# A change to a kernel

A Trainium2 kernel in raw Bass. Each change is traced through the code before it is run; then its result is given, and at the end why.

## The inputs

From the reference program:

~~~python
kernel_name = 'mk_cond_seq_d4_seqx_r8_e497c7'
~~~

The reference program's inputs, by name, type and shape:

~~~text
x: float32 [4, 256, 128]
cond_1024: float32 [4, 128]
mask_BxSxSx11_ik0: int32 [4, 256, 256, 11]
L0_cond_W_mod: float32 [128, 768]
L0_cond_b_mod: float32 [768]
L0_cond_W_qkv: float32 [128, 3072]
L0_cond_W_out: float32 [1024, 128]
L0_cond_b_out: float32 [128]
L0_cond_W1: float32 [128, 512]
L0_cond_b1: float32 [512]
L0_cond_W2: float32 [512, 128]
L0_cond_b2: float32 [128]
L1_cond_W_self: float32 [128, 256]
L1_cond_b_self: float32 [128]
L1_cond_w_bias: float32 [11]
L1_cond_b_bias: float32 []
L1_cond_Wq: float32 [2, 128, 128]
L1_cond_bq: float32 [2, 128]
L1_cond_Wk: float32 [2, 128, 128]
L1_cond_bk: float32 [2, 128]
L1_cond_Wout: float32 [2, 16, 8, 128]
L1_cond_bout: float32 [2, 128]
L2_cond_ln_g: float32 [128]
L2_cond_ln_b: float32 [128]
L2_cond_Wg: float32 [128, 128]
L2_cond_bg: float32 [128]
L2_cond_Wb: float32 [128, 128]
L2_cond_bb: float32 [128]
L2_cond_Wqkv: float32 [384, 128]
L2_cond_bqkv: float32 [384]
L2_cond_Wp: float32 [128, 128]
L2_cond_bp: float32 [128]
L2_cond_W1: float32 [512, 128]
L2_cond_b1: float32 [512]
L2_cond_W2: float32 [128, 512]
L2_cond_b2: float32 [128]
L3_cond_Wqkv: float32 [128, 384]
L3_cond_Wproj: float32 [128, 128]
L3_cond_bproj: float32 [128]
L3_cond_W1: float32 [128, 512]
L3_cond_b1: float32 [512]
L3_cond_W2: float32 [512, 128]
L3_cond_b2: float32 [128]
L3_cond_g1: float32 [128]
L3_cond_be1: float32 [128]
L3_cond_g2: float32 [128]
L3_cond_be2: float32 [128]
L3_cond_Wada: float32 [128, 768]
L3_cond_bada: float32 [768]
~~~

## The kernel

This version passes the check below. Parts that the changes do not touch are left out, as marked.

~~~python
import math
from contextlib import ExitStack
import concourse.bass as bass
from concourse import mybir
ALU = mybir.AluOpType
ACT = mybir.ActivationFunctionType
AX_X = mybir.AxisListType.X
F32 = mybir.dt.float32
BF16 = mybir.dt.bfloat16
I32 = mybir.dt.int32
B, T, D = 4, 256, 128
ROOMS = 2
H_ROOMS = 3
NT = T // 128
H = 16
DH0 = 64
DH = D // H
FF = 512
FC = FF // 128
NG, NL = 20, 11
NEG = -9000000000000000.0
MASKED = -1.0e30
EPS = 1e-5
W0_COLS = dict(mod=6 * D, v=H * DH0, out=8 * D, w1=FF, w2=FF)
W1_COLS = dict(self_v=D, self_q=D, q=2 * D, k=2 * D, out=2 * D)
W2_COLS = dict(gamma=D, beta=D, q=D, k=D, v=D)
W3_COLS = dict(q=D, k=D, v=D, w1=FF, w2=FF, ada=6 * D)
VEC_COLS = dict(mods=14, b_out0=1, b2_0=1, b1_0=4, b_self=1, bq1=2, bk1=2, bout1=2,
                ln_g=1, ln_b=1, bq2=1, bk2=1, bp=1, bproj=1, b2_3=1, b1_3=4, g1=1, be1=1, g2=1, be2=1, cond=4)
def columns(widths):
    at, out = 0, {}
    for name, n in widths.items():
        out[name] = (at, at + n)
        at += n
    return out, at
# ... lines 36 to 39 left out
VEC_AT, VEC_N = columns(VEC_COLS)
(SC0A, SH0A, G0A, GB0A, SC0B, SH0B, G0B, GB0B, SC2, SH2, G2, GB2,
 SC3A, SH3A, G3A, GB3A, SC3B, SH3B, G3B, GB3B) = range(20)
MODS = 20
GH = 4
GROUPS = H // GH
ST_LAG = GH + 2
PV_LAG = ST_LAG + 2
O_LAG = PV_LAG + 1
STEPS = H + O_LAG + 1
PT_RING = 3
EXP_LN_SET = "natural_log_exp_and_others"
GELU_SET = "gelu_and_others"
PARTS = 3
SLOTS = PARTS * PARTS
HEADS_PER_O = {0: 2, 2: 4, 3: 4}
EXP_SCALE = {0: float(DH0) ** -0.5, 2: 1.0, 3: float(DH) ** -0.5}
L1_UNITS = 2 * NT
L1_MASK, L1_MAX, L1_EXP, L1_SUM, L1_WEIGHTS, L1_TURN, L1_COPY, L1_Y, L1_ADD = 1, 2, 3, 4, 4, 5, 6, 7, 8
L1_LAG = L1_ADD
ATTENTIONS = [(layer, b) for layer in (0, 2, 3) for b in range(B)]
HEAVY = [phase for layer, b in ATTENTIONS for phase in ([("gv", b)] if layer == 0 else []) + [("attention", layer, b)]]
def before(layer, b):
    return [("norm", "0a", b)] if layer == 0 else [("norm", f"{layer}a", b), ("qkv", layer, b)]
def after(layer, b):
    return {0: [("norm", "0b", b), ("mlp", 0, b), ("layer1", b)], 2: [("norm", "2b", b)],
            3: [("norm", "3b", b), ("mlp", 3, b)]}[layer]
LIGHT = before(0, 0) + before(0, 1) + [("late mods",)] + [("edges", b) for b in range(B)]
for _n, _a in enumerate(ATTENTIONS):
    LIGHT += before(*ATTENTIONS[_n + ROOMS]) if _n + ROOMS < len(ATTENTIONS) else []
    LIGHT += [("project", *_a)] + after(*_a)
FM_TICK = 5
Y_TICK = 2
TICKS = {"late mods": 2, "norm": FM_TICK + 2, "edges": 8, "gv": H // 2 + 2 * NT + 1, "attention": 2 * STEPS, "project": 2,
         "mlp": Y_TICK + 2, "layer1": 7 + L1_UNITS + L1_LAG + 1, "qkv": 5}
STACK_TICKS = 18
EXTRA_EVERY = 4
U_BASE = {a: H * n for n, a in enumerate(ATTENTIONS)}
G_BASE = {a: GROUPS * n for n, a in enumerate(ATTENTIONS)}
O_BASE = {a: sum(H // HEADS_PER_O[x[0]] for x in ATTENTIONS[:n]) for n, a in enumerate(ATTENTIONS)}
NORMS = [p for p in LIGHT if p[0] == "norm"]
NORMS_TO_H = [p for p in NORMS if p[1] != "2b"]
X_UPDATES = [p for p in LIGHT if p[0] in ("project", "mlp", "layer1") or p[:2] == ("norm", "2b")]
QKVS = [p for p in LIGHT if p[0] == "qkv"]
MLPS = [p for p in LIGHT if p[0] == "mlp"]
def x_before(phase):
    earlier = [p for p in LIGHT[:LIGHT.index(phase)] if p in X_UPDATES and p[-1] == phase[-1]]
    return X_UPDATES.index(earlier[-1]) + 1 if earlier else 0
def x_after(*phase):
    return X_UPDATES.index(phase) + 1
def h_after(name, b):
    return NORMS_TO_H.index(("norm", name, b)) + 1
def mT_step_of(group):
    return GH * (group + 1) + 1
SCORE_TICKS = 2 * H - 1
def schedule():
    order, ticks, ended = [], {}, {}
    step = 0
    def tick(phase):
        order[-1][phase in LIGHT].append(phase)
        ticks[phase] = ticks.get(phase, 0) + 1
        if ticks[phase] == TICKS[phase[0]]:
            ended[phase] = step
    def can_start(phase):
        name, *args = phase
        if name == "gv":
            return ("norm", "0a", *args) in ended
        if name == "attention":
            layer, b = args
            n = ATTENTIONS.index((layer, b))
            if n >= ROOMS and ("project", *ATTENTIONS[n - ROOMS]) not in ended:
                return False
            return ticks.get(("gv", b), 0) >= 2 if layer == 0 else ended.get(("qkv", layer, b), step) + STACK_TICKS <= step
        if name == "project":
            return ("attention", *args) in ended
        if name == "norm" and args[0] == "0a":
            return args[1] < H_ROOMS or ("attention", 0, args[1] - H_ROOMS) in ended
        if name == "qkv":
            return ticks.get(("attention", *ATTENTIONS[ATTENTIONS.index(tuple(args)) - ROOMS]), 0) > SCORE_TICKS
        return True
    while len(ended) < len(HEAVY) + len(LIGHT):
        order.append(([], []))
        last = None
        for phase in HEAVY:
            if phase not in ended and (phase in ticks or (can_start(phase) and (
                    last is None or last[0] == "gv" or ticks.get(last, 0) > SCORE_TICKS))):
                tick(phase)
            last = phase
        extra = step % EXTRA_EVERY == 0 and any(p[:2] == ("attention", 0) for p in order[-1][0])
        for _ in range(2 if extra else 1):
            phase = next((p for p in LIGHT if p not in ended), None)
            if phase and (phase in ticks or can_start(phase)):
                tick(phase)
        step += 1
    return order
def walk(phases, light_first=False):
    going = {}
    for heavy, light in SCHEDULE:
        for phase in light + heavy if light_first else heavy + light:
            if phase not in going:
                name, *args = phase
                going[phase] = phases[name](*args) if name in phases else iter(())
            next(going[phase], None)
def mT_step(i):
    return next((g for g in range(GROUPS) if mT_step_of(g) == i), None)
SCHEDULE = schedule()
def s_plan():
    plan = []
    def gv(b):
        for n in range(H // 2):
            plan.append(("G", n, b))
            yield
        for t in range(NT):
            for name in ("V by act", "V by dve"):
                plan.append((name, t, b))
                yield
    def attention(*a):
        for i in range(STEPS):
            if i < H:
                plan.append(("s", U_BASE[a] + i))
            yield
            if mT_step(i) is not None:
                plan.append(("mT", G_BASE[a] + mT_step(i)))
            yield
    walk(dict(gv=gv, attention=attention))
    return plan
S_PLAN = s_plan()
S_BANK_OF = {key: n % 2 for n, key in enumerate(S_PLAN)}
def o_at(layer, i):
    v, n = i - O_LAG, HEADS_PER_O[layer]
    return v // n if 0 <= v < H and v % n == n - 1 else None
def work_plan():
    plan = []
    def norm(name, b):
        plan.append(("tok", name, b))
        for _ in range(FM_TICK):
            yield
        plan.append(("fm", name, b))
        yield
    def late_mods():
        plan.extend([("mods",), ("qw",)])
        yield
    def project(layer, b):
        plan.append(("proj", layer, b))
        yield
    def mlp(layer, b):
        plan.extend(("ff", layer, c, b) for c in range(2))
        for _ in range(Y_TICK):
            yield
        plan.append(("y", layer, b))
        yield
    def layer1(b):
        plan.append(("nz", b))
        yield
# ... lines 194 to 202 left out
        for i in range(L1_UNITS + L1_LAG):
# ... lines 204 to 209 left out
            yield
    def qkv(layer, b):
        plan.extend([("qk", layer, b), ("v", layer, b)])
        yield
    walk({"late mods": late_mods} | dict(norm=norm, project=project, mlp=mlp, layer1=layer1, qkv=qkv))
    return {key: n for n, key in enumerate(plan)}
WORK = work_plan()
def cond_seq_kernel(nc, x_t, adj, w0, wqk0, w1, w2, w3, wp2, wproj3, vecs, rows, out_t):
    with ExitStack() as ctx:
        def sb(name, shape, dt=F32):
            return ctx.enter_context(nc.sbuf_tensor(name, shape, dt))
        def sem(name):
            return ctx.enter_context(nc.semaphore(name))
# ... lines 223 to 242 left out
        silu = sb("silu", [128, 3, B])
# ... lines 244 to 259 left out
        v0 = room[:, :, :].rearrange("p r (t n) -> p r t n", t=NT)
# ... lines 261 to 298 left out
        psum = ctx.enter_context(nc.psum_tensor("psum", [128, 8, 512], F32))
        S_BANK, ST_BANK, O_BANK, W_BANK = 0, 2, 4, 6
        scratch = nc.dram_tensor("scratch", [ROOMS, PARTS, 2, D, T], BF16).ap()
# ... lines 302 to 310 left out
        act_exp_c = sem("act_exp_c")
        silu_ready = sem("silu_ready")
        setup_step = sem("setup_step")
        mods_full = sem("mods_full")
        a0_full = sem("a0_full")
        a0_free = sem("a0_free")
        def col(at, name, i=0, n=1):
            return vec[:, VEC_AT[name][0] + i:VEC_AT[name][0] + i + n]
        with nc.Block() as block:
            @block.sync
            def _(sp):
                mod0 = slice(*W0_AT["mod"])
                sp.dma_start(vec[:], vecs).then_inc(first_in, 16)
                sp.dma_start(w0s[:, mod0], w0[:, mod0]).then_inc(first_in, 16)
                sp.dma_start(xT[:, 0, :], x_t[0]).then_inc(x_loaded[0], 16)
                sp.dma_start(wqk0s, wqk0).then_inc(wqk_in, 16)
                for b in range(1, B):
                    sp.dma_start(xT[:, b, :], x_t[b]).then_inc(x_loaded[b], 16)
                sp.dma_start(w0s[:, mod0.stop:], w0[:, mod0.stop:]).then_inc(weights_in, 16)
                sp.dma_start(wbias[:], rows[0:1, D:D + NL + 1].broadcast_to([128, NL + 1])).then_inc(weights_in, 16)
                sp.dma_start(w1s[:], w1).then_inc(weights_in, 16)
                sp.dma_start(w2s[:], w2).then_inc(weights_in, 16)
                sp.dma_start(w3s[:], w3).then_inc(weights_in, 16)
                sp.dma_start(bv2[:], rows[0:1, 0:D].broadcast_to([128, D])).then_inc(weights_in, 16)
            @block.gpsimd
            def _(pool):
                done = [0]
                def step(ins):
                    done[0] += 1
                    ins.then_inc(consts_step, 1)
                    pool.wait_ge(consts_step, done[0])
                step(nc.gpsimd.memset(ident[:], 0.0))
                step(nc.gpsimd.affine_select(out=ident[:], in_=ident[:], compare_op=ALU.not_equal, fill=1.0, base=0,
                                             pattern=[[-1, 128]], channel_multiplier=1))
                nc.gpsimd.tensor_copy(identb[:], ident[:]).then_inc(consts, 1)
                nc.gpsimd.memset(zero[:], 0.0)
                nc.gpsimd.memset(eps[:], EPS)
                nc.gpsimd.memset(lnd[:], -0.5 * math.log(D))
                nc.gpsimd.memset(ones[:], 1.0).then_inc(consts, 1)
            @block.scalar
            def _(act):
                act.wait_ge(first_in, 32)
                nc.scalar.activation(silu[:, 0, :], col(0, "cond", 0, B), ACT.Exp, scale=-1.0).then_inc(act_exp_c, 1)
                for n in range(4):
                    act.wait_ge(a0_full, n + 1)
                    nc.scalar.copy(a0[:, 4 * n:4 * n + 4, :], psum[:, n % 2, :]).then_inc(a0_free, 1)
            @block.vector
            def _(dve):
                done = [0]
                def step(ins):
                    done[0] += 1
                    ins.then_inc(setup_step, 1)
                    dve.wait_ge(setup_step, done[0])
                dve.wait_ge(first_in, 32)
                dve.wait_ge(act_exp_c, 1)
                step(nc.vector.tensor_scalar(silu[:, 1, :], silu[:, 0, :], 1.0, None, ALU.add))
                step(nc.vector.reciprocal(silu[:, 2, :], silu[:, 1, :]))
                nc.vector.tensor_tensor(silu[:, 0, :], silu[:, 2, :], col(0, "cond", 0, B), ALU.mult).then_inc(silu_ready, 1)
                dve.wait_ge(mods_full, 1)
                step(nc.vector.tensor_tensor(raw[:, 0:6, :], psum[:, 2, 0:6 * B].rearrange("p (c b) -> p c b", b=B),
                                             col(0, "mods", 0, 6).unsqueeze(2).broadcast_to([128, 6, B]), ALU.add))
                def block_mods(base, sc, sh, gate, bias):
                    nc.vector.tensor_scalar(mods_all[:, base, :], raw[:, sc, :], 1.0, None, ALU.add)
                    nc.vector.tensor_copy(mods_all[:, base + 1, :], raw[:, sh, :])
                    nc.vector.tensor_copy(mods_all[:, base + 2, :], raw[:, gate, :])
                    step(nc.vector.tensor_scalar(mods_all[:, base + 3, :], raw[:, gate, :], bias, None, ALU.mult))
                block_mods(SC0A, 1, 0, 2, col(0, "b_out0"))
                block_mods(SC0B, 4, 3, 5, col(0, "b2_0"))
                nc.vector.tensor_scalar(bq1s[:], col(0, "bq1", 0, 2), float(DH) ** -0.5, None, ALU.mult)
                nc.vector.tensor_tensor(bout1[:], col(0, "bout1", 0), col(0, "bout1", 1), ALU.add)
            @block.tensor
            def _(pe):
                pe.wait_ge(first_in, 32)
                pe.wait_ge(silu_ready, 1)
                for c in range(6):
                    at = W0_AT["mod"][0] + D * c
                    mm = nc.tensor.matmul(psum[:, 2, B * c:B * c + B], w0s[:, at:at + D], silu[:, 0, :],
                                          start=True, stop=True)
                mm.then_inc(mods_full, 1)
                pe.wait_ge(wqk_in, 16)
                for n in range(4):
                    if n >= 2:
                        pe.wait_ge(a0_free, n - 1)
                    for h in range(4 * n, 4 * n + 4):
                        mm = nc.tensor.matmul(psum[:, n % 2, D * (h % 4):D * (h % 4) + D], wqk0s[:, 0, h, :],
                                              wqk0s[:, 1, h, :], start=True, stop=True)
                    mm.then_inc(a0_full, 1)
# ... lines 398 to 415 left out
        v_by_act = sem("v_by_act")
        v_by_dve = sem("v_by_dve")
        vpad_ready = sem("vpad_ready")
        part1_ready = sem("part1_ready")
# ... lines 420 to 457 left out
        def slot(key):
            return WORK[key] % 2
        def bank(key):
            return psum[:, W_BANK + slot(key), :]
        def wait_full(eng, key):
            eng.wait_ge(work_full[slot(key)], WORK[key] // 2 + 1)
        read_by = {}
        in_order = list(WORK)
        def wait_free(pe, key):
            if WORK[key] >= 2:
                signal, value = read_by[in_order[WORK[key] - 2]]
                pe.wait_ge(signal, value)
        def s_bank(*key):
            return psum[:, S_BANK + S_BANK_OF[key], :]
        def wait_s_bank_free(pe, *key):
            at = S_PLAN.index(key)
            if at >= 2:
                kind, n, *b = S_PLAN[at - 2]
                reader, of_batch = {"s": (max_done, 0), "mT": (mT_ready, 0), "G": (g_ready, H // 2),
                                    "V by act": (v_by_act, NT), "V by dve": (v_by_dve, NT)}[kind]
                pe.wait_ge(reader, n + 1 + (of_batch * b[0] if b else 0))
        def mod(i, b):
            return mods_all[:, i, b:b + 1]
        with nc.Block() as block:
            @block.sync
            def _(sp):
                for b in range(B):
                    if b >= ROOMS:
                        sp.wait_ge(cond_step, 7 * (b - ROOMS) + 4)
                    for n in range(NT):
                        nodes = slice(n * 128, (n + 1) * 128)
                        sp.dma_start(adj_s[:, b % ROOMS, 0, n, :].rearrange("p (m l) -> p m l", l=NL),
                                     adj[b, nodes, 0:NG, :]).then_inc(adj_loaded[b], 16)
                        sp.dma_start(adj_s[:, b % ROOMS, 1, n, :].rearrange("p (m l) -> p m l", l=NL),
                                     adj[b, 0:NG, nodes, :].rearrange("m p l -> p m l")).then_inc(adj_loaded[b], 16)
                sp.wait_ge(pads_zero, 2)
                for src, dst in ((wp2, wpad[2]), (wproj3, wpad[3])):
                    by_j = src.rearrange("(g j d) n -> j d g n", g=4, j=4)
                    for j in range(4):
                        sp.dma_start(dst[32 * j:32 * j + DH, :, :], by_j[j]).then_inc(pads_in, 16)
                for a, (_, layer, b) in enumerate(QKVS):
                    r = b % ROOMS
                    if a >= ROOMS:
                        sp.wait_ge(stack_ready, 16 * 2 * SLOTS * (a - ROOMS + 1))
                    for p in range(PARTS):
                        sp.wait_ge((part1_ready, part2_ready, part3_ready)[p], (2, 1, 1)[p] * (a + 1))
                        sp.dma_start(scratch[r, p].rearrange("s f t -> f s t"), parts[:, r, p]
                                     ).then_inc(part_in_dram[p], 16)
                    sp.wait_ge(st_full, U_BASE[ATTENTIONS[B + a - ROOMS]] + H)
                    if a < ROOMS:
                        sp.wait_ge(stack_zero, 4 * (a + 1))
                    for p in range(PARTS):
                        sp.wait_ge(part_in_dram[p], 16 * (a + 1))
                        for s in range(2):
                            by_head = scratch[r, p, s].rearrange("(h d) t -> d h t", d=DH)
                            for o in range(PARTS):
                                n = PARTS * p + o if s == 0 else PARTS * o + p
                                sp.dma_start(stacks[DH * n:DH * n + DH, r, s], by_head).then_inc(stack_ready, 16)
                for b in range(B):
                    sp.wait_ge(x_ready, x_after("mlp", 3, b))
                    sp.dma_start(out_t[b], xT[:, b, :]).then_inc(out_stored, 16)
                sp.wait_ge(out_stored, 16 * B)
            @block.gpsimd
            def _(pool):
                zeros = [0]
                latest = {}
                def attention(layer, b):
                    q0 = 128 if layer == 3 else 0
                    for i in range(STEPS):
                        yield
                        if 0 <= i - ST_LAG < H:
                            u = U_BASE[layer, b] + i - ST_LAG
                            pool.wait_ge(pt_ready, u + 1)
                            if u >= 2:
                                pool.wait_ge(pt_used, u - 1)
                            nc.gpsimd.tensor_tensor(pairsum[:, u % 2, q0:T], pt[:, u % PT_RING, q0:T],
                                                    pt[:, u % PT_RING, T:2 * T - q0], ALU.add
                                                    ).then_inc(pairsum_ready, 1)
                            latest[pairsum_ready] = u + 1
                        n = i - H - ST_LAG
                        if layer == 0 and b >= B - ROOMS and n >= 0:
                            for signal, value in latest.items():
                                pool.wait_ge(signal, value)
                            if n == 0:
                                pool.wait_ge(st_full, U_BASE[layer, b] + H)
                            nc.gpsimd.memset(big[64:128, b % ROOMS, n * H * T // 4:(n + 1) * H * T // 4], 0.0
                                             ).then_inc(stack_zero, 1)
                            zeros[0] += 1
                            pool.wait_ge(stack_zero, zeros[0])
                        yield
                def layer1(b):
                    first = L1_UNITS * b
                    for _ in range(7):
                        yield
                    for tick in range(L1_UNITS + L1_LAG):
# ... lines 553 to 570 left out
                        if 0 <= w < L1_UNITS:
# ... lines 572 to 574 left out
                            nc.gpsimd.tensor_tensor(wgt[:, w % 2, :, 0:NG], aff[:, w],
                                                    arec[:, w, :].unsqueeze(2).broadcast_to([128, H, NG]),
                                                    ALU.mult).then_inc(wgt_ready, 1)
                            latest[wgt_ready] = first + w + 1
                        yield
                def norm(name, b):
                    for _ in range(3):
                        yield
                    gb = {"0a": GB0A, "0b": GB0B, "2a": GB2, "2b": SH2, "3a": GB3A, "3b": GB3B}[name]
                    updates = x_before(("norm", name, b))
                    if updates:
                        pool.wait_ge(x_ready, updates)
                    else:
                        pool.wait_ge(x_loaded[b], 16)
                    nc.gpsimd.tensor_scalar(xb[:, b], xT[:, b], mod(gb, b), None, ALU.add).then_inc(xb_ready, 1)
                    latest[xb_ready] = NORMS.index(("norm", name, b)) + 1
                done = [0]
                def step(ins):
                    done[0] += 1
                    ins.then_inc(more_step, 1)
                    pool.wait_ge(more_step, done[0])
# ... lines 596 to 624 left out
            def _(act):
                def norm(name, b):
                    n = NORMS.index(("norm", name, b))
                    yield
# ... lines 629 to 644 left out
                    read_by[fm] = (h_ready, h_after(name, b))
                def gv(b):
                    act.wait_ge(h_ready, h_after("0a", b))
                    nc.scalar.copy(hTb[:, b % H_ROOMS], hT0[:, b % H_ROOMS]).then_inc(hb_ready, 1)
# ... lines 649 to 653 left out
                    for t in range(NT):
                        if b >= ROOMS:
                            act.wait_ge(pt_used, U_BASE[0, b - ROOMS] + H)
                        act.wait_ge(v_full, 2 * (NT * b + t) + 1)
                        nc.scalar.copy(v0[:, b % ROOMS, t, 0:512], s_bank("V by act", t, b)).then_inc(v_by_act, 1)
                        yield
                        yield
                def attention(layer, b):
                    width = NT * T if layer != 3 else T + 128
                    for i in range(STEPS):
                        yield
                        g = mT_step(i)
                        if g is not None:
                            at = G_BASE[layer, b] + g
                            act.wait_ge(mT_full, at + 1)
                            nc.scalar.copy(mT[:, at % 2, :], s_bank("mT", at)[:, 0:T // 2].bitcast(BF16)
                                           ).then_inc(mT_ready, 1)
                        if 0 <= i - ST_LAG < H:
                            u = U_BASE[layer, b] + i - ST_LAG
                            act.wait_ge(st_full, u + 1)
                            if u >= PT_RING:
                                act.wait_ge(pt_used, u - PT_RING + 1)
                            nc.scalar.activation(pt[:, u % PT_RING, 0:width], psum[:, ST_BANK + u % 2, 0:width],
                                                 ACT.Exp, scale=EXP_SCALE[layer]).then_inc(pt_ready, 1)
                        o = o_at(layer, i)
                        if o is not None:
                            o += O_BASE[layer, b]
                            act.wait_ge(pt_used, U_BASE[layer, b] + i - O_LAG + 1)
                            if o >= 2:
                                act.wait_ge(o_done, o - 1)
                            nc.scalar.activation(rden[:, o % 2, :], psum[:, O_BANK + o % 2, T:2 * T],
                                                 ACT.Ln).then_inc(lnsum_ready, 1)
                            act.wait_ge(lnsum_ready, o + 1)
                            nc.scalar.activation(rden[:, o % 2, :], rden[:, o % 2, :], ACT.Exp, scale=-1.0,
                                                 bias=(lnd if layer == 2 else zero)[:, 0:1]).then_inc(rden_ready, 1)
                        yield
                def mlp(layer, b):
                    yield
                    nc.scalar.preload_act_table_set(GELU_SET)
                    for c in range(FC):
                        key = ("ff", layer, c // 2, b)
                        wait_full(act, key)
                        done = FC * MLPS.index(("mlp", layer, b)) + c + 1
                        nc.scalar.activation(ff[:, c, :], bank(key)[:, (c % 2) * T:(c % 2 + 1) * T], ACT.Gelu,
                                             bias=col(0, "b1_0" if layer == 0 else "b1_3", c)
                                             ).then_inc(ff_ready, 1)
                        read_by[key] = (ff_ready, done)
                    nc.scalar.preload_act_table_set(EXP_LN_SET)
                def layer1(b):
                    first = L1_UNITS * b
                    for _ in range(3):
# ... lines 705 to 719 left out
                    for tick in range(L1_UNITS + L1_LAG):
# ... lines 721 to 732 left out
                        yield
                def qkv(layer, b):
                    a = QKVS.index(("qkv", layer, b))
                    yield
# ... lines 737 to 742 left out
                    for s, name in enumerate("qk"):
                        nc.scalar.activation(parts[:, b % ROOMS, 0, s], bank(key)[:, s * T:(s + 1) * T], ACT.Identity,
                                             bias=col(0, f"b{name}2") if layer == 2 else zero[:, 0:1]
                                             ).then_inc(part1_ready, 1)
                    yield
# ... lines 748 to 750 left out
                nc.scalar.preload_act_table_set(EXP_LN_SET)
                walk(dict(norm=norm, gv=gv, attention=attention, mlp=mlp, layer1=layer1, qkv=qkv), light_first=True)
            @block.vector
            def _(dve):
                xb_at = [0] * B
                def gated(key, b, gate, x_updates):
                    wait_full(dve, key)
                    dve.wait_ge(xb_ready, xb_at[b])
                    nc.vector.scalar_tensor_tensor(out=xT[:, b], in0=bank(key)[:, 0:T], scalar=mod(gate, b),
                                                   in1=xb[:, b], op0=ALU.mult, op1=ALU.add
                                                   ).then_inc(x_ready, 1)
                    read_by[key] = (x_ready, x_updates)
                def norm(name, b):
                    sc = {"0a": SC0A, "0b": SC0B, "2a": SC2, "2b": SC2, "3a": SC3A, "3b": SC3B}[name]
                    n = NORMS.index(("norm", name, b))
                    tok, fm = ("tok", name, b), ("fm", name, b)
                    yield
# ... lines 768 to 778 left out
                    for t in range(NT):
                        nc.vector.tensor_scalar(xn[:, t, :], bank(tok)[:, t * 128:(t + 1) * 128],
                                                mv[:, t, 0:1], rstd[:, t:t + 1], ALU.subtract, ALU.mult
                                                ).then_inc(xn_ready, 1)
                    read_by[tok] = (xn_ready, NT * (n + 1))
                    xb_at[b] = n + 1
                    for _ in range(FM_TICK - 2):
                        yield
                    wait_full(dve, fm)
                    if name == "2b":
                        dve.wait_ge(xb_ready, xb_at[b])
                        nc.vector.scalar_tensor_tensor(out=xT[:, b], in0=bank(fm)[:, 0:T], scalar=mod(sc, b),
                                                       in1=xb[:, b], op0=ALU.mult, op1=ALU.add
                                                       ).then_inc(x_ready, 1)
                        read_by[fm] = (x_ready, x_after("norm", "2b", b))
                    yield
                def gv(b):
                    for n in range(H // 2):
                        if b >= ROOMS and n == 0:
                            dve.wait_ge(st_full, U_BASE[0, b - ROOMS] + H)
                        dve.wait_ge(g_full, H // 2 * b + n + 1)
                        nc.vector.tensor_copy(gT[:, b % ROOMS, 2 * n:2 * n + 2], s_bank("G", n, b).rearrange(
                            "p (h t) -> p h t", h=2)).then_inc(g_ready, 1)
                        yield
                    for t in range(NT):
                        yield
                        if b >= ROOMS:
                            dve.wait_ge(pt_used, U_BASE[0, b - ROOMS] + H)
                        dve.wait_ge(v_full, 2 * (NT * b + t) + 2)
                        nc.vector.tensor_copy(v0[:, b % ROOMS, t, 512:1024], s_bank("V by dve", t, b)).then_inc(v_by_dve, 1)
                        yield
                def attention(layer, b):
                    for i in range(STEPS):
                        if i < H:
                            u = U_BASE[layer, b] + i
                            at = G_BASE[layer, b] + i // GH
                            g, j = at % 2, i % GH
                            bk = s_bank("s", u)
                            dve.wait_ge(s_full, u + 1)
                            if layer == 3:
                                nc.vector.tensor_reduce(negm[:, g, 0, j:j + 1], bk[:, 0:128], AX_X, ALU.max,
                                                        negate=True)
                                ins = nc.vector.tensor_reduce(negm[:, g, 1, j:j + 1], bk[:, 128:384], AX_X,
                                                              ALU.max, negate=True)
                            else:
                                ins = nc.vector.tensor_reduce(negm[:, g, :, j], bk.rearrange("p (q k) -> p q k", q=NT),
                                                              AX_X, ALU.max, negate=True)
                            ins.then_inc(max_done, 1)
                            if j == GH - 1:
                                dve.wait_ge(max_done, u + 1)
                                if at >= 2:
                                    dve.wait_ge(mT_full, at - 1)
                                if at == 0:
                                    dve.wait_ge(more_consts, 1)
                                hi, lo = m2[:, g, :, 0:GH], m2[:, g, :, GH:2 * GH]
                                nc.vector.tensor_copy(hi, negm[:, g]).then_inc(negm_hi, 1)
                                dve.wait_ge(negm_hi, at + 1)
                                nc.vector.tensor_tensor(lo, negm[:, g], hi, ALU.subtract).then_inc(m2_ready, 1)
                        yield
                        o = o_at(layer, i - 1)
                        if o is not None:
                            c = o
                            o += O_BASE[layer, b]
                            dve.wait_ge(rden_ready, o + 1)
                            nc.vector.tensor_tensor(oT[:, b % ROOMS, c, :], psum[:, O_BANK + o % 2, 0:T],
                                                    rden[:, o % 2, :], ALU.mult).then_inc(o_done, 1)
                        yield
                def project(layer, b):
                    yield
                    gated(("proj", layer, b), b, {0: G0A, 2: G2, 3: G3A}[layer], x_after("project", layer, b))
                def mlp(layer, b):
                    for _ in range(Y_TICK + 1):
                        yield
                    gated(("y", layer, b), b, {0: G0B, 3: G3B}[layer], x_after("mlp", layer, b))
                def late_mods():
                    yield
                    done = [0]
                    def step(ins):
                        done[0] += 1
                        ins.then_inc(late_step, 1)
                        dve.wait_ge(late_step, done[0])
                    wait_full(dve, ("mods",))
                    step(nc.vector.tensor_tensor(raw[:, 6:14, :], bank(("mods",))[:, 0:8 * B].rearrange(
                        "p (c b) -> p c b", b=B), col(0, "mods", 6, 8).unsqueeze(2).broadcast_to([128, 8, B]), ALU.add))
                    read_by["mods",] = (late_step, 1)
                    def mod4(i):
                        return mods_all[:, i, :]
                    for base, sc, sh, gate, bias in ((SC3A, 7, 6, 8, "bproj"), (SC3B, 10, 9, 11, "b2_3")):
                        nc.vector.tensor_scalar(mod4(base), raw[:, sc, :], 1.0, None, ALU.add)
                        nc.vector.tensor_copy(mod4(base + 1), raw[:, sh, :])
                        nc.vector.tensor_copy(mod4(base + 2), raw[:, gate, :])
                        step(nc.vector.tensor_scalar(mod4(base + 3), raw[:, gate, :], col(0, bias), None, ALU.mult))
                    for sc, gain, be in ((SC3A, "g1", "be1"), (SC3B, "g2", "be2")):
                        step(nc.vector.scalar_tensor_tensor(out=mod4(sc + 1), in0=mod4(sc), scalar=col(0, be),
                                                            in1=mod4(sc + 1), op0=ALU.mult, op1=ALU.add))
                        step(nc.vector.tensor_scalar(mod4(sc), mod4(sc), col(0, gain), None, ALU.mult))
                    nc.vector.tensor_scalar(mod4(SC2), raw[:, 12, :], col(0, "ln_g"), None, ALU.mult)
                    nc.vector.scalar_tensor_tensor(out=mod4(SH2), in0=raw[:, 12, :], scalar=col(0, "ln_b"),
                                                   in1=raw[:, 13, :], op0=ALU.mult, op1=ALU.add)
                    step(nc.vector.memset(mod4(G2), 1.0))
                    step(nc.vector.tensor_scalar(mod4(GB2), mod4(G2), col(0, "bp"), None, ALU.mult))
                    wait_full(dve, ("qw",))
                    step(nc.vector.tensor_copy(qw_all[:], bank(("qw",))[0:1, 0:B * D]))
                    read_by["qw",] = (late_step, done[0])
                def edges(b):
                    adj_m = [adj_s[:, b % ROOMS, d].rearrange("p i (m l) -> p (i m) l", l=NL) for d in range(2)]
                    wb = wbias[:, 0:NL].unsqueeze(1).broadcast_to([128, NT * NG, NL])
# ... lines 886 to 889 left out
                    for d in range(2):
                        yield
                        nc.vector.tensor_tensor(adj_w[:, d], adj_m[d], wb, ALU.mult).then_inc(adjw_ready, 1)
                    for d in range(2):
                        yield
# ... lines 895 to 900 left out
                    dve.wait_ge(cond_step, 7 * b + 4)
                    nc.vector.tensor_scalar(keep1[:, b], cond1[:], 0.0, None, ALU.is_gt).then_inc(cond_step, 1)
                    dve.wait_ge(cond_step, 7 * b + 5)
                    nc.vector.tensor_scalar(cond1[:], keep1[:, b], 1.0, -NEG, ALU.subtract, ALU.mult
# ... lines 905 to 909 left out
                    yield
                def layer1(b):
                    first = L1_UNITS * b
                    yield
# ... lines 914 to 937 left out
                    for d in range(2):
                        src = bank(("v1", b))[:, d * D:(d + 1) * D].unsqueeze(1)
                        nc.vector.tensor_tensor(vbd[:, d], src.broadcast_to([128, 4, D]), mask2[:], ALU.mult
                                                ).then_inc(vbd_ready, 1)
                    read_by["v1", b] = (vbd_ready, 2 * (b + 1))
                    yield
                    for tick in range(L1_UNITS + L1_LAG):
                        w = tick - L1_ADD
                        if 0 <= w < L1_UNITS:
# ... lines 947 to 956 left out
                        if 0 <= i < L1_UNITS:
# ... lines 958 to 960 left out
                            nc.vector.tensor_tensor(aff[:, i], bank(("s1", i, b))[:, 0:H * NG].rearrange(
                                "p (h m) -> p h m", h=H), keep, ALU.mult).then_inc(aff_masked, 1)
                            read_by["s1", i, b] = (aff_masked, first + i + 1)
                        w = tick - L1_MAX
# ... lines 965 to 975 left out
                    nc.vector.scalar_tensor_tensor(out=xT[:, b], in0=sfb[:], scalar=0.0, in1=xT[:, b],
                                                   op0=ALU.max, op1=ALU.add).then_inc(x_ready, 1)
                def qkv(layer, b):
                    a = QKVS.index(("qkv", layer, b))
                    qk, v = ("qk", layer, b), ("v", layer, b)
                    yield
                    yield
                    dve.wait_ge(part1_ready, 2 * (a + 1))
                    for s, name in enumerate("qk"):
                        nc.vector.scalar_tensor_tensor(out=rest[:, b % ROOMS, s], in0=bank(qk)[:, s * T:(s + 1) * T],
                                                       scalar=col(0, f"b{name}2") if layer == 2 else zero[:, 0:1],
                                                       in1=parts[:, b % ROOMS, 0, s], op0=ALU.add, op1=ALU.subtract
                                                       ).then_inc(rest_ready, 1)
                    read_by[qk] = (rest_ready, 2 * (a + 1))
                    wait_full(dve, v)
                    vroom = a % H_ROOMS
                    if a >= H_ROOMS:
                        dve.wait_ge(pt_used, U_BASE[ATTENTIONS[B + a - H_ROOMS]] + H)
                    for t in range(NT):
                        src = bank(v)[:, t * D:(t + 1) * D].rearrange("p (h d) -> p h d", h=H)
                        if layer == 2:
                            ins = nc.vector.tensor_tensor(vpad[:, vroom, t, :, 0:DH], src,
                                                          bv2[:, :].rearrange("p (h d) -> p h d", h=H), ALU.add)
                        else:
                            ins = nc.vector.tensor_copy(vpad[:, vroom, t, :, 0:DH], src)
                        ins.then_inc(vpad_ready, 1)
                    read_by[v] = (vpad_ready, NT * (a + 1))
                    yield
                    yield
                    dve.wait_ge(part2_ready, a + 1)
                    nc.vector.tensor_tensor(parts[:, b % ROOMS, 2], rest[:, b % ROOMS], parts[:, b % ROOMS, 1], ALU.subtract
                                            ).then_inc(part3_ready, 1)
                walk({"late mods": late_mods} | dict(norm=norm, gv=gv, attention=attention, project=project, mlp=mlp, edges=edges,
                          layer1=layer1, qkv=qkv), light_first=True)
            @block.tensor
            def _(pe):
                def done(ins, key):
                    ins.then_inc(work_full[slot(key)], 1)
                def norm(name, b):
                    n = NORMS.index(("norm", name, b))
                    if x_before(("norm", name, b)):
                        pe.wait_ge(x_ready, x_before(("norm", name, b)))
                    else:
                        pe.wait_ge(x_loaded[b], 16)
                    key = ("tok", name, b)
                    wait_free(pe, key)
                    for t in range(NT):
                        ins = nc.tensor.transpose(bank(key)[:, t * 128:(t + 1) * 128], xT[:, b, t * 128:(t + 1) * 128],
                                                  ident[:])
                    done(ins, key)
                    for _ in range(FM_TICK):
                        yield
                    key = ("fm", name, b)
                    wait_free(pe, key)
                    pe.wait_ge(xn_ready, NT * (n + 1))
                    for t in range(NT):
                        ins = nc.tensor.transpose(bank(key)[:, t * 128:(t + 1) * 128], xn[:, t, :], ident[:])
                    done(ins, key)
                    yield
                def gv(b):
                    pe.wait_ge(h_ready, h_after("0a", b))
                    for n in range(H // 2):
                        wait_s_bank_free(pe, "G", n, b)
                        for h in (2 * n, 2 * n + 1):
                            ins = nc.tensor.matmul(s_bank("G", n, b)[:, (h % 2) * T:(h % 2 + 1) * T], a0[:, h, :],
                                                   hT0[:, b % H_ROOMS], start=True, stop=True)
                        ins.then_inc(g_full, 1)
                        yield
                    pe.wait_ge(weights_in, 16 * 6)
                    for t in range(NT):
                        for n, key in enumerate((("V by act", t, b), ("V by dve", t, b))):
                            wait_s_bank_free(pe, *key)
                            at = W0_AT["v"][0] + 512 * n
                            nc.tensor.matmul(s_bank(*key), hT0[:, b % H_ROOMS, t * 128:(t + 1) * 128],
                                             w0s[:, at:at + 512], start=True, stop=True).then_inc(v_full, 1)
                            yield
                def attention(layer, b):
                    hpo = HEADS_PER_O[layer]
                    if layer != 0:
                        a = QKVS.index(("qkv", layer, b))
                        vroom = a % H_ROOMS
                    g_base, u_base, o_base = G_BASE[layer, b], U_BASE[layer, b], O_BASE[layer, b]
                    def scores(h):
                        u = u_base + h
                        bk = s_bank("s", u)
                        wait_s_bank_free(pe, "s", u)
                        keys = hTb[:, b % H_ROOMS] if layer == 0 else stacks[:, b % ROOMS, 1, h]
# ... lines 1063 to 1077 left out
                    def shift_rows(g):
                        wait_s_bank_free(pe, "mT", g_base + g)
                        pe.wait_ge(m2_ready, g_base + g + 1)
                        dst = s_bank("mT", g_base + g)[:, 0:T // 2].bitcast(BF16)
                        for q in range(NT):
                            ins = nc.tensor.transpose(dst[:, q * 128:(q + 1) * 128], m2[:, (g_base + g) % 2, q, :],
                                                      identb[:])
                        ins.then_inc(mT_full, 1)
# ... lines 1086 to 1111 left out
                    def values(h):
# ... lines 1113 to 1117 left out
                        if h == 0 and layer == 0:
                            pe.wait_ge(v_by_act, NT * (b + 1))
                            pe.wait_ge(v_by_dve, NT * (b + 1))
                        if h == 0 and layer != 0:
                            pe.wait_ge(vpad_ready, NT * (a + 1))
# ... lines 1123 to 1141 left out
                    for i in range(STEPS):
# ... lines 1143 to 1151 left out
                        yield
                def late_mods():
                    cond = col(0, "cond", 0, B)
                    pe.wait_ge(weights_in, 16 * 6)
# ... lines 1156 to 1168 left out
                    yield
                def project(layer, b):
                    chunks = H // HEADS_PER_O[layer]
                    key = ("proj", layer, b)
# ... lines 1173 to 1182 left out
                    yield
                def mlp(layer, b):
                    ws, at = (w0s, W0_AT) if layer == 0 else (w3s, W3_AT)
                    pe.wait_ge(h_ready, h_after("0b" if layer == 0 else "3b", b))
# ... lines 1187 to 1198 left out
                    for c in range(FC):
                        pe.wait_ge(ff_ready, FC * MLPS.index(("mlp", layer, b)) + c + 1)
                        ins = nc.tensor.matmul(bank(key)[:, 0:T], ws[:, at["w2"][0] + c * 128:at["w2"][0] + (c + 1) * 128],
                                               ff[:, c, :], start=(c == 0), stop=(c == FC - 1))
                    done(ins, key)
                    yield
                def layer1(b):
                    first = L1_UNITS * b
                    def w1(name, d=0):
                        at = W1_AT[name][0] + d * D
                        return w1s[:, at:at + D]
                    pe.wait_ge(x_ready, x_after("mlp", 0, b))
                    wait_free(pe, ("nz", b))
                    done(nc.tensor.matmul(bank(("nz", b))[0:1, 0:T], ones[:, 0:1], xT[:, b], start=True, stop=True),
# ... lines 1213 to 1244 left out
                    yield
                    for i in range(L1_UNITS + L1_LAG):
                        w = i - L1_Y
                        if 0 <= w < L1_UNITS:
# ... lines 1249 to 1267 left out
                        w = i - L1_TURN
                        if 0 <= w < L1_UNITS:
                            key = ("wT", w, b)
                            wait_free(pe, key)
                            pe.wait_ge(wgt_ready, first + w + 1)
                            for c in range(4):
                                ins = nc.tensor.transpose(bank(key)[:, c * 128:(c + 1) * 128],
                                                          wgt[:, w % 2, 4 * c:4 * c + 4, :].rearrange(
                                                              "p h m -> p (h m)"), ident[:])
                            done(ins, key)
                        yield
                def qkv(layer, b):
                    ws, at = (w2s, W2_AT) if layer == 2 else (w3s, W3_AT)
                    pe.wait_ge(h_ready, h_after(f"{layer}a", b))
                    key = ("qk", layer, b)
                    wait_free(pe, key)
                    for s, name in enumerate("qk"):
                        ins = nc.tensor.matmul(bank(key)[:, s * T:(s + 1) * T], ws[:, at[name][0]:at[name][1]], hL[:],
                                               start=True, stop=True)
                    done(ins, key)
                    key = ("v", layer, b)
                    wait_free(pe, key)
                    for t in range(NT):
                        ins = nc.tensor.matmul(bank(key)[:, t * D:(t + 1) * D], hL[:, t * 128:(t + 1) * 128],
                                               ws[:, at["v"][0]:at["v"][1]], start=True, stop=True)
                    done(ins, key)
                    yield
                walk({"late mods": late_mods} | dict(norm=norm, gv=gv, attention=attention, project=project, mlp=mlp, layer1=layer1, qkv=qkv))
def kernel(**inputs):
    import numpy as np
    import concourse.bacc as bacc
    from concourse.bass_utils import run_bass_kernel_spmd
    a = {k: np.asarray(v) for k, v in inputs.items()}
    def pack(*blocks):
        return np.ascontiguousarray(np.concatenate(blocks, axis=1))
    def heads_out(w):
        c = w.shape[0] // 128
        return w.reshape(c, 128, w.shape[1]).transpose(1, 0, 2).reshape(128, c * w.shape[1])
    def vcols(*vectors):
        return [v.reshape(-1, 128).T for v in vectors]
    qkv0 = a["L0_cond_W_qkv"]
    hd = H * DH0
    wqk0 = np.stack([qkv0[:, 0:hd].T.reshape(H, DH0, D), qkv0[:, hd:2 * hd].T.reshape(H, DH0, D)])
    w2qkv = a["L2_cond_Wqkv"].reshape(D, 3, D)
    b2qkv = a["L2_cond_bqkv"].reshape(D, 3)
    self_t = a["L1_cond_W_self"].T
    mod2 = pack(*vcols(a["L0_cond_b_mod"], a["L3_cond_bada"], a["L2_cond_bg"], a["L2_cond_bb"]))
    arrays = {
        "x_t": a["x"].transpose(0, 2, 1),
        "adj": a["mask_BxSxSx11_ik0"],
        "w0": pack(a["L0_cond_W_mod"], qkv0[:, 2 * hd:], heads_out(a["L0_cond_W_out"]), a["L0_cond_W1"],
                   heads_out(a["L0_cond_W2"])),
        "wqk0": wqk0.transpose(2, 0, 1, 3),
        "w1": pack(self_t[0:D], self_t[D:], *[a["L1_cond_Wq"][d].T for d in range(2)],
                   *[a["L1_cond_Wk"][d].T for d in range(2)],
                   *[a["L1_cond_Wout"][d].reshape(D, D).T for d in range(2)]),
        "w2": pack(a["L2_cond_Wg"].T, a["L2_cond_Wb"].T, *[w2qkv[:, c].T for c in range(3)]),
        "w3": pack(a["L3_cond_Wqkv"], a["L3_cond_W1"], heads_out(a["L3_cond_W2"]), a["L3_cond_Wada"]),
        "wp2": a["L2_cond_Wp"].T,
        "wproj3": a["L3_cond_Wproj"],
        "vecs": pack(mod2, *vcols(
            a["L0_cond_b_out"], a["L0_cond_b2"], a["L0_cond_b1"], a["L1_cond_b_self"], a["L1_cond_bq"], a["L1_cond_bk"],
            a["L1_cond_bout"], a["L2_cond_ln_g"], a["L2_cond_ln_b"], b2qkv[:, 0], b2qkv[:, 1], a["L2_cond_bp"],
            a["L3_cond_bproj"], a["L3_cond_b2"], a["L3_cond_b1"], a["L3_cond_g1"], a["L3_cond_be1"], a["L3_cond_g2"],
            a["L3_cond_be2"], a["cond_1024"])),
        "rows": np.concatenate([b2qkv[:, 2], a["L1_cond_w_bias"], a["L1_cond_b_bias"].reshape(1)]).reshape(1, -1),
    }
    nc = bacc.Bacc("TRN2", target_bir_lowering=False, num_devices=1)
    args = {}
    for name, v in arrays.items():
        arrays[name] = v = np.ascontiguousarray(v)
        args[name] = nc.dram_tensor(name, v.shape, mybir.dt.from_np(v.dtype), kind="ExternalInput").ap()
    out_t = nc.dram_tensor("out_t", (B, D, T), F32, kind="ExternalOutput").ap()
    cond_seq_kernel(nc, out_t=out_t, **args)
    r = run_bass_kernel_spmd(nc, [arrays], core_ids=[0])
    return np.ascontiguousarray(r.results[0]["out_t"].transpose(0, 2, 1))
~~~

## The check

Each version is built for the chip and then run in the instruction-level simulator with its race detector on. The run must end, and the outputs must be finite and agree with the reference within bounds. A version can fail by a data race, a semaphore race, a deadlock, NaN or inf, wrong values, a read of memory that it has not written, or a refusal by the build. The simulator fills memory that was never written with NaN and refuses most reads of bytes that still belong to an earlier tile. The race detector takes semaphore waits and drains, with what follows from them, as order. Queue order serves between TensorE's matmuls and transposes, except in the row-tile case below; on another engine it does not order a compute instruction's write after an earlier compute instruction's read, whatever the distance. It also counts as data races, when nothing orders them, two engines on one PSUM bank and 32-partition quadrant, reads included; two matmuls from different row tiles of one tiling mode into one bank and quadrant; and two Pool instructions in which different Q7 cores both read or both write the same 16 partitions, the cores being counted from each operand's start partition. A wait on an engine's compute instruction covers its earlier compute instructions. Most reads of SBUF or PSUM bytes last written under another tensor's name are refused, padding included.

## Change 1, to the kernel above

~~~diff
--- before.py
+++ after.py
@@ -122,7 +122,7 @@
         last = None
         for phase in HEAVY:
             if phase not in ended and (phase in ticks or (can_start(phase) and (
-                    last is None or last[0] == "gv" or ticks.get(last, 0) > SCORE_TICKS))):
+                    last is None or last[0] == "gv" or ticks.get(last, 0) > SCORE_TICKS + 1))):
                 tick(phase)
             last = phase
         extra = step % EXTRA_EVERY == 0 and any(p[:2] == ("attention", 0) for p in order[-1][0])
~~~

### Trace

1. The only hunk changes one comparison in `schedule()`. A later heavy phase now starts once its predecessor has `ticks > SCORE_TICKS + 1`, so 33 ticks instead of 32. Everything derived from SCHEDULE shifts: S_PLAN and S_BANK_OF (banks 0-1), WORK (banks 6-7), and issue order on ACT, DVE, Pool and PE. No operand shape or semaphore increment is altered.

2. Does `schedule()` still end? An attention has 2*26 = 52 ticks, so 33 is reached. The `qkv` gate keeps its own `> SCORE_TICKS`. The attention gate needs `project` of n-2, which LIGHT lists earlier. The loop terminates.

3. Offsets. Between attentions of layers 2 and 3 the successor now starts at the predecessor's tick index 32 (was 31). In layer 0, `gv(b+1)` starts at index 32. The next attention needs `ticks.get(("gv", b), 0) >= 2`, so it starts at index 33 (was 32). A third attention starts at 64 or later, after the first ended at 51, so overlap stays at two.

4. S banks, layers 2 and 3. `mT_step_of` gives i = 5, 9, 13, 17, and the last transpose falls at index 2*17+1 = 35. The plan reads s15@30, n0@32, n1@34, mT@35, n2@36. Each entry waits for the reader of the entry two before: mT waits `max_done` of n0, n2 waits that of n1, and n3@38 waits `mT_ready`. These point backwards.

5. S banks, layer 0. Plan: G0@32, G1@33, n0@33, G2@34, mT@35, G3@35, n1@35, G4@36. Here n1 waits for `mT_ready`, which ACT raises in the same step. Formerly G5@36 waited for mT@35, a step apart. ACT walks light first and PE heavy first, so can ACT's light work of that step wait for PE light work queued behind n1?

6. Steps by hand. `norm 0a 0` occupies 0-6, gv(0) starts at 7 and attention(0,0) at 8. gv(1) starts at 40 and attention(0,1) at 41, so the critical step is 43. gv(2) starts at 73 and attention(0,2) at 74: critical step 76. gv(3) starts at 106 and attention(0,3) at 107: critical step 109. Of these only 76 is divisible by EXTRA_EVERY and takes two light ticks.

7. Light work there. Edges end at 39, and `norm 0a 2` runs 40-44, so step 43 is its tick index 4, between the token and fm work. `project(0,0)` waits for attention(0,0), which ends at 59, and runs 59-60. `norm 0b 0` ends at 65, mlp at 68, and layer1(0) begins at 69. Doubled ticks at 72 put its indices 8 and 9 at step 76, loop ticks 1 and 2 after the seven opening ticks. L1_EXP = 3 and L1_COPY = 6 are not reached, so by those constants ACT has no unit work. ACT's lines 721-732 are left out and not guessed at. DVE may wait there for PE light work, but n1 waits only for ACT's copy. At step 109 layer1(1) is at the single index 9, again loop tick 2. No printed line closes a cycle.

8. ACT's heavy part in that step begins with the predecessor's `act.wait_ge(mT_full, at + 1)` and the copy, before the exp. PE issued that transpose ahead of G3 and n1. The wait is met.

9. Rings. The `mT[:, at % 2, :]` copy relies on `mT_full` covering PE's earlier reads of group at-2. Across attentions, the successor's first transpose is at its index 11, predecessor index 43 or 44 at the earliest. Group 2 ends with u = 11, whose exp is at i = 17, index 35. That least distance grew. `negm` reuse is ordered by `s_full` behind PE's wait on `m2_ready`: predecessor g3 is transposed at 35, and successor g1 begins at 40 or later.

10. O banks: in layer 0, o=6 is divided by DVE at i = 23, index 47. The successor's values, by PV_LAG = 8, come at 50. Their waits are in left-out lines. ACT's o>=2 wait on `o_done` is by counter and unchanged.

11. Stacks and rooms. SP waits for `st_full`, `stack_zero` and `part_in_dram` by value. Pool's zeroing at i = 22..25 waits for its earlier work and `st_full`. `vpad` waits for `pt_used` of three attentions back, which has ended by then. `gv(3)` needs `norm 0a 3`, done at step 90, before 106. `project(0,1)` finishes at 92, before 107.

12. Weighing: plans and engine programs come from the same SCHEDULE, and in layer 0 overlapping distances widen. The riskiest new access is the score matmul n1 into the bank of the predecessor's last mT in the same step. `pe.wait_ge(reader, n + 1 + ...)` with `mT_ready` orders it, and ACT reaches that copy. The forecast is a pass, with residual doubt about deadlock in left-out layer1 lines.

Verdict before the run: it passes the check (chance of passing: 85 in 100).

### Result

The version deadlocked.

~~~text
DeadlockException: Deadlock detected!
simulate(): machine quiescent with 38 timeline(s) still parked — deadlock:
  Core 0: PE waits for DVE, DVE waits for PE.
  Core 0: PE is stuck at I-5300 (Matmult, kernel.py:1180): o_done (Sem164) is 15 and must be >= 16. DVE I-3184 (TensorTensor, kernel.py:843) would add 1, but comes 2 instructions after I-3181, where DVE is stuck; 48 more instructions would add to it.
  Core 0: DVE is
~~~

## Trying a fix

PE is stuck in `project` at `o_done` 15 of 16: the missing count is `attention(0,1)`'s last `oT` product, DVE's I-3184. DVE's stuck I-3181 is two instructions earlier; its text is cut. Recounted, `attention(0,1)` runs steps 41-92, since `SCORE_TICKS + 1` moved it from 40-91. Heavy phases tick first, so `project(0,1)` may start at 92. As 92 divides by `EXTRA_EVERY` and layer 0 is active, both its ticks land there. DVE walks light first: `gated` likely waits for PE's projection, ahead of the attention tick that feeds it. Before, the ticks fell at 91 and 92. A repair must keep the second light tick out of a step that ends an attention; guarding `extra` leaves earlier steps unchanged.

~~~diff
--- before.py
+++ after.py
@@ -127,4 +127,5 @@
             last = phase
         extra = step % EXTRA_EVERY == 0 and any(p[:2] == ("attention", 0) for p in order[-1][0])
+        extra = extra and not any(p[0] == "attention" and p in ended for p in order[-1][0])
         for _ in range(2 if extra else 1):
             phase = next((p for p in LIGHT if p not in ended), None)
~~~

Layer 0 attentions end at 59, 92, 125 and 158, so only step 92 loses its second tick. `project(0,1)` takes 92 and 93: DVE issues the last `oT` before it reaches `gated`. Later light work moves; `layer1(1)` starts at 103 and stands at index 8 in critical step 109, loop tick 1, before `L1_EXP`. `project(0,2)` falls at 128-129 and `attention(2,0)` at 146. Left-out `layer1` waits under the new alignment are the remaining risk, and a pass is likely. Chance of passing: 87 in 100.

The patched version passed the check.

The run confirms the cure, though not on a chip: `project(0,1)` no longer gets both ticks in step 92, and the later start of the heavy phases stays. The patch gives up one extra light tick there. Its guard on `extra` covers any attention that ends in a step with an extra tick, so the cure no longer hangs on the step number modulo `EXTRA_EVERY`. The word "must" in the try is too strong: only a second tick of `project` in that step does the harm, and a repair could also give `gated` a later tick. No other printed place is shown to need mending.

## Why change 1 failed

The deciding rule comes from the code and the message: an engine stream held at a wait never reaches the later increment in the same stream. The message's text on DVE's own wait is cut; the printed code and "DVE waits for PE" make it the `wait_full` in `gated`. Before the change only the step number protected `project`: attention(0,1) ended at 91, which is not divisible by `EXTRA_EVERY`. A chip would hang too, since the Trainium skill's page "Debugging Trainium Hangs" names unsatisfiable semaphore waits as a cause (not run).

The trace in hindsight. Step 11 held the decisive number: "`project(0,1)` finishes at 92". Attention(0,1) starts at 41, so its index 51 is also step 92. The trace used the figure only to clear attention(0,3), which starts at 107, and never compared it with DVE's light-first order. `SCHEDULE`, `walk(..., light_first=True)`, `gated` and the `o_at(layer, i - 1)` branch are all printed; PE's wait in `project` is left out.

Step 6 applied the two-light-tick test to steps 43, 76 and 109, where the mT transpose meets the successor's scores, and not to the steps where attentions end. Step 10 considered o=6 but not the last o, which `project` needs. Step 12's "overlapping distances widen" treated a phase shift as harmless, although `step % EXTRA_EVERY` depends on absolute step numbers. Step 1 is wrong that `WORK` shifts: light phases tick one after another in the order of `LIGHT`, so its order stays. Step 3 gives index 32 as the start of every successor in layers 2 and 3, but there it is only the earliest: by the printed gates attention(2,0) would start at 145, `qkv(2,1)` would end at 164, and with `STACK_TICKS` attention(2,1) would start at 182, index 37, so step 4's plan does not describe that pair. The tick arithmetic that was recounted (59, 69, 76, 90, 109) holds for the failing version.

To carry over. When a change shifts the start of phases in a static schedule that can give a phase several ticks in one step, recompute where each phase ends. Check whether a consumer's several ticks can collapse into its producer's last step on an engine that walks the consumer first.
